# A change to a kernel

A Trainium2 kernel in raw Bass. Each change is traced through the code before it is run; then its result is given, and at the end why.

## The inputs

The reference program's inputs, by name, type and shape:

~~~text
L0_attn_x: float32 [8, 1024, 256]
L0_attn_Wq: float32 [256, 256]
L0_attn_bq: float32 [256]
L0_attn_Wk: float32 [256, 256]
L0_attn_bk: float32 [256]
L0_attn_Wv: float32 [256, 256]
L0_attn_bv: float32 [256]
L0_attn_Wo: float32 [256, 256]
L0_attn_bo: float32 [256]
L0_ffn_wqkv: float32 [2, 256, 1536]
L0_ffn_q_scale: float32 [2, 64]
L0_ffn_k_scale: float32 [2, 64]
L0_ffn_wo: float32 [2, 512, 256]
L0_ffn_ln_g: float32 [2, 256]
L0_ffn_ln_b: float32 [2, 256]
L0_ffn_w1: float32 [2, 256, 1364]
L0_ffn_b1: float32 [2, 1364]
L0_ffn_w2: float32 [2, 682, 256]
L0_ffn_b2: float32 [2, 256]
L0_c: float32 [8, 256]
L0_wmod: float32 [256, 1536]
~~~

## The kernel

This version passes the check below. Parts that the changes do not touch are left out, as marked.

~~~python
from contextlib import ExitStack
from functools import partial
import numpy as np
import concourse.bass as bass
from concourse import mybir
F32 = mybir.dt.float32
BF16 = mybir.dt.bfloat16
I32 = mybir.dt.int32
ALU = mybir.AluOpType
ACT = mybir.ActivationFunctionType
AX = mybir.AxisListType
P = 128
D = 256
KC = D // P
STREAMS = 2
AH, AD = 16, 16
AG = P // AD
QUARTERS = 4
AV = AD + 1
DEPTH, LH, LD = 2, 8, 64
INNER = LH * LD
PAIRS = LH // 2
LV = LD + 1
HID = 682
HC = -(-HID // P)
LAST = HID - (HC - 1) * P
WINDOW = 128
MASKED = -1e30
EPS_LN, EPS_DEN = 1e-5, 1e-6
MAGIC = float(0x5F3759DF)
FILLS_A = [("z", 0), ("qk", 1), ("v", 2), ("phi", 3),
           ("score0", 1), ("score1", 0), ("score2", 3), ("score3", 1), ("num", 2), ("kv", 0),
           ("o", 3), ("wo", 1)]
FILLS_L = [("x", 1), ("k", 3), ("q", 2), ("v", 0), ("qT", 1), ("kT", 0),
           ("sim0", 1), ("sim1", 2), ("p0", 0), ("sim2", 1), ("p1", 0), ("sim3", 2), ("p2", 0), ("o0", 3),
           ("p3", 0), ("o1", 3), ("o", 0), ("wo", 1), ("z", 2), ("ag0", 3), ("ag1", 0), ("ag2", 1), ("w2", 2)]
def bank_turns():
    turn, count = {}, [0] * 4
    for key, bank in [(("A", k), b) for k, b in FILLS_A] + [((l, k), b) for l in range(DEPTH) for k, b in FILLS_L]:
        turn[key] = (bank, count[bank])
        count[bank] += 1
    return turn, count
TURN, FILLS = bank_turns()
STEPS_A = ["norm_a", "turn_z_a", "project_a", "turn_phi", "scores", "numerators", "turn_o_a", "out_a", "modulate"]
ATTEND_BESIDE_FFN = [
    (0, "turn_q"), (0, "turn_k"), (0, "sim0"), (1, "norm"), (0, "sim1"), (0, "pair0"), (1, "turn_z"), (0, "pair1"),
    (1, "widen0"), (0, "pair2"), (1, "widen1"), (0, "pair3"), (1, "widen2"), (1, "narrow"), (1, "turn_x"),
    (1, "project_k"), (0, "last_pair"), (1, "project_q"), (0, "turn_o"), (1, "project_v"), (0, "project_o")]
TO_ATTENTION = ("turn_x", "project_k", "project_q", "project_v")
def issue_order():
    order = [(s, step, 0) for step in STEPS_A for s in range(STREAMS)]
    order += [(0, step, 0) for step in TO_ATTENTION]
    for l in range(DEPTH):
        for a in range(STREAMS):
            other, lo = 1 - a, l if a == 1 else l - 1
            for who, step in ATTEND_BESIDE_FFN:
                if who == 0:
                    order.append((a, step, l))
                elif step in TO_ATTENTION:
                    if lo + 1 < DEPTH:
                        order.append((other, step, lo + 1))
                elif lo >= 0:
                    order.append((other, step, lo))
    order += [(1, step, DEPTH - 1) for who, step in ATTEND_BESIDE_FFN if who == 1 and step not in TO_ATTENTION]
    return order
ORDER = issue_order()
CHAIN = 100
def adaln_block(nc, x, waT, woaT, ba, bo, wqkv, qs, ks, wo, ln_g, ln_b, w1, b1, w2, b2, cT, wmod,
                rotary, ident, causal, blockdiag, window, out):
    B = cT.shape[1]
    STREAM_TILES = out.shape[1]
    ROUNDS = B // STREAMS
    TILES = STREAM_TILES // ROUNDS
    mod_dram = nc.dram_tensor("mod_rows", (B, 6 * D), F32, kind="Internal").ap()
    with ExitStack() as ctx:
        def sb(name, shape, dt=F32):
            return ctx.enter_context(nc.sbuf_tensor(name, shape, dt))
        def sem(name):
            return ctx.enter_context(nc.semaphore(name))
        def each(make, name, *a):
            return [make(f"{name}_{s}", *a) for s in range(STREAMS)]
        WA = sb("WA", [P, KC, 3 * D])
        WOA = sb("WOA", [P, KC, D])
        WQKV = sb("WQKV", [P, DEPTH, KC, 3 * INNER])
        WO = sb("WO", [P, DEPTH, INNER // P, D])
        W1 = sb("W1", [P, DEPTH, KC, 2 * HID])
        W2 = sb("W2", [P, DEPTH, HC, D])
        BA = sb("BA", [P, 3 * D])
        BO = sb("BO", [P, D])
        B2 = sb("B2", [P, DEPTH * D])
        B1 = sb("B1", [P, DEPTH * 2 * HC])
        LN = sb("LN", [P, 2 * DEPTH * KC])
        ROT = sb("ROT", [P, DEPTH, TILES, 2, 2, LD])
        IDENT = sb("IDENT", [P, P])
        IDENTB = sb("IDENTB", [P, P], BF16)
        CAUSAL = sb("CAUSAL", [P, P])
        ZERO = sb("ZERO", [P, 1])
        BLOCKDIAG = sb("BLOCKDIAG", [P, AH * AV])
        WINDOWB = sb("WINDOWB", [P, 2, 2 * 2 * WINDOW], BF16)
        xin = each(sb, "xin", [P, D])
        x1 = each(sb, "x1", [P, D])
        xl = each(sb, "xl", [P, D])
        mod = each(sb, "mod", [P, 4 * D])
        modT = each(sb, "modT", [P, 2 * KC])
        state = each(sb, "state", [P, AH * AV])
        tailcol = each(sb, "tailcol", [P, DEPTH])
        tailrow = each(sb, "tailrow", [1, DEPTH, P])
        qT = each(sb, "qT", [P, 2, PAIRS, P])
        kprev = each(sb, "kprev", [P, DEPTH, PAIRS, P])
        vprev = each(sb, "vprev", [P, DEPTH, LH, LV])
        st = each(sb, "st", [P, 2, 6])
        mv = each(sb, "mv", [P, 2])
        rs = each(sb, "rs", [P, 4, 2 * LH])
        z = each(sb, "z", [P, D])
        zT = each(sb, "zT", [P, KC, P + 1])
        v1 = each(sb, "v1", [P, AH, AV])
        vw = each(sb, "vw", [P, LH, LV])
        mx = each(sb, "mx", [P, 2, LH])
        rd = each(sb, "rd", [P, 2, AH])
        xs2 = each(sb, "xs2", [P, P])
        spare = each(sb, "spare", [P, 1])
        y = each(sb, "y", [P, D])
        SCRATCH = 5632
        scratch = each(sb, "scratch", [P, SCRATCH])
        def carve(at, *shape):
            n = int(np.prod(shape))
            assert at + n <= SCRATCH
            names = " ".join("abcd"[:len(shape)])
            sizes = dict(zip("bcd", shape[1:]))
            return [t[:, at:at + n].rearrange(f"p ({names}) -> p {names}", **sizes) for t in scratch]
        qkb = carve(0, 2 * AH, AD)
        ex = carve(512, 2 * AH, AD)
        below = carve(1024, 2 * AH, AD)
        spreadq = carve(0, KC, AG, P)
        t0 = carve(0, AH * AV)
        phi = carve(2048, 2, D)
        phiT = carve(2560, 2, KC, P)
        sm = carve(3072, AH, P)
        oa = carve(5120, AH, AD)
        oaT = carve(5376, KC, P)
        sq = carve(0, 2, LH, LD)
        rot1 = carve(1024, 2, LH, LD)
        rot2 = carve(2048, 2, LH, LD)
        qk = carve(3072, 2, PAIRS, P)
        kT = carve(4608, PAIRS, P)
# ... lines 146 to 152 left out
        bank = [[ctx.enter_context(nc.psum_tensor(f"bank_{s}_{b}", [P, 512], F32)) for b in range(4)]
# ... lines 154 to 163 left out
        chain = each(sem, "vector_chain")
        z_ready = each(sem, "z_ready")
        exp_ready, below_ready, phi_ready, state_ready, x1_ready, xl_ready, y_ready, y_stored = (
            each(sem, "exp_ready"), each(sem, "below_ready"), each(sem, "phi_ready"), each(sem, "state_ready"),
            each(sem, "x1_ready"), each(sem, "xl_ready"), each(sem, "y_ready"), each(sem, "y_stored"))
        squares_ready = each(sem, "squares_ready")
        q_ready, ksum_ready, knorm_ready, k_ready = (
            each(sem, "q_ready"), each(sem, "ksum_ready"), each(sem, "knorm_ready"), each(sem, "k_ready"))
        negmax_ready = each(sem, "negmax_ready")
        kv_moved = each(sem, "kv_moved")
        tail_read, tail_saved, shifted = each(sem, "tail_read"), each(sem, "tail_saved"), each(sem, "shifted")
        tail_used = each(sem, "tail_used")
        gelu_ready = each(sem, "gelu_ready")
        xb_ready = each(sem, "xb_ready")
        def held(s, key):
            return bank[s][TURN[key][0]]
        def wait_free(eng, s, n, key):
            b, turn = TURN[key]
            eng.wait_ge(drained[s][b], n[s] * FILLS[b] + turn)
        def wait_filled(eng, s, n, key):
            b, turn = TURN[key]
            eng.wait_ge(filled[s][b], n[s] * FILLS[b] + (turn + 1))
        def wait_drained(eng, s, n, key):
            b, turn = TURN[key]
            eng.wait_ge(drained[s][b], n[s] * FILLS[b] + (turn + 1))
        def fill(s, key):
            return filled[s][TURN[key][0]]
        def drain(s, key):
            return drained[s][TURN[key][0]]
        WEIGHT_LOADS = 8 + 5 * DEPTH + 5
        NCONST = 12
        WM = [ROT[:, l].rearrange("p t q f d -> p (t q f d)")[:, 0:6 * D] for l in range(DEPTH)]
# ... lines 196 to 201 left out
        def own(eng, value, most):
            copies = []
            for s in range(STREAMS):
                reg = eng.alloc_register(f"stream_{s}_{nc.next_id()}")
                eng.reg_mov(reg, value)
                copies.append(eng.snap(reg, min_val=0, max_val=most))
            return copies
        def issue(steps):
            for s, step, l in ORDER:
                if step in steps:
                    steps[step](s, l)
        block = ctx.enter_context(nc.Block())
        @block.sync
        def _(sp):
            count = [0]
            def load(dst, src):
                sp.dma_start(dst, src).then_inc(weights_loaded, 16)
                count[0] += 1
# ... lines 220 to 249 left out
            with sp.Fori(0, ROUNDS) as j:
                with sp.Fori(0, TILES) as i:
                    n, i = own(sp, j * TILES + i, STREAM_TILES - 1), own(sp, i, TILES - 1)
                    def prefetch(s, l):
                        sp.wait_ge(x1_ready[s], n[s] + 1)
                        sp.dma_start(xin[s][:], x[s, bass.ds(n[s] + 1, 1)].rearrange("o p d -> (o p) d")).then_inc(xin_loaded[s], 16)
                    def last_token(s, l):
                        if l == 0:
                            sp.wait_ge(tails_zeroed[s], j + 1)
                            sp.wait_ge(tail_saved[s], j * (TILES * 16 * DEPTH) + i[s] * (16 * DEPTH))
                            sp.wait_ge(z_ready[s], n[s] * 3 + 1)
                        else:
                            sp.wait_ge(z_ready[s], n[s] * 3 + (1 + l))
                            sp.wait_ge(tail_saved[s], n[s] * (16 * DEPTH) + 16 * l)
                        sp.dma_start(xs2[s][0:1, :], tailrow[s][:, l]).then_inc(tail_read[s], 16)
                    def shift_tokens(s, l):
                        wait_drained(sp, s, n, (l, "wo"))
                        sp.dma_start(xs2[s][1:P, :], xl[s][0:P - 1, P:D]).then_inc(shifted[s], 16)
                        sp.wait_ge(tail_read[s], n[s] * (16 * DEPTH) + 16 * (l + 1))
                        sp.dma_start(tailrow[s][:, l], xl[s][P - 1:P, P:D]).then_inc(tail_saved[s], 16)
                    def store(s, l):
                        if l == DEPTH - 1:
                            sp.wait_ge(y_ready[s], n[s] + 1)
                            sp.dma_start(out[s, bass.ds(n[s], 1)].rearrange("o p d -> (o p) d"), y[s][:]).then_inc(y_stored[s], 16)
# ... lines 274 to 279 left out
        def _(pe):
            def project(s, n, key, lhsT, rhs, cols, rows=P):
                wait_free(pe, s, n, key)
                for c in range(len(lhsT)):
                    mm = nc.tensor.matmul(held(s, key)[0:rows, 0:cols], lhsT[c], rhs[c],
                                          start=(c == 0), stop=(c == len(lhsT) - 1))
                mm.then_inc(fill(s, key), 1)
            def turn(s, n, key, blocks):
                wait_free(pe, s, n, key)
                for k, b in enumerate(blocks):
                    mm = nc.tensor.transpose(held(s, key)[:, k * P:(k + 1) * P], b, IDENT[:])
                mm.then_inc(fill(s, key), 1)
            def halves(t):
                return [t[:, c * P:(c + 1) * P] for c in range(KC)]
# ... lines 294 to 303 left out
            with pe.Fori(0, ROUNDS) as j:
                with pe.Fori(0, TILES) as i:
                    n, i = own(pe, j * TILES + i, STREAM_TILES - 1), own(pe, i, TILES - 1)
                    def a_turn_z(s, l):
                        pe.wait_ge(z_ready[s], n[s] * 3 + 1)
                        turn(s, n, ("A", "z"), halves(z[s]))
                    def a_project(s, l):
                        wait_drained(pe, s, n, ("A", "z"))
                        h = [zT[s][:, c, 0:P] for c in range(KC)]
                        project(s, n, ("A", "qk"), h, [WA[:, c, 0:2 * D] for c in range(KC)], 2 * D)
                        project(s, n, ("A", "v"), h, [WA[:, c, 2 * D:] for c in range(KC)], D)
                    def a_turn_phi(s, l):
                        pe.wait_ge(phi_ready[s], n[s] + 1)
                        turn(s, n, ("A", "phi"), [phi[s][:, q, c * P:(c + 1) * P] for q in range(2) for c in range(KC)])
                    def a_scores(s, l):
                        wait_drained(pe, s, n, ("A", "phi"))
                        for m in range(QUARTERS):
                            key = ("A", f"score{m}")
                            wait_free(pe, s, n, key)
                            c, g = m // 2, m % 2 * (AG // 2)
                            if c == 0:
                                for who in (spread_by_scalar, spread_by_vector):
                                    pe.wait_ge(who[s], n[s] * 2 + (m % 2 + 1))
                            nc.tensor.matmul(held(s, key)[:], phiT[s][:, 1, c], spreadq[s][:, c, g:g + AG // 2].rearrange("p g t -> p (g t)"),
                                             start=True, stop=True).then_inc(fill(s, key), 1)
# ... lines 329 to 351 left out
                    def a_turn_o(s, l):
                        wait_drained(pe, s, n, ("A", "num"))
                        flat = oa[s].rearrange("p h d -> p (h d)")
                        turn(s, n, ("A", "o"), halves(flat))
                    def a_out(s, l):
                        wait_drained(pe, s, n, ("A", "o"))
                        project(s, n, ("A", "wo"), [oaT[s][:, c] for c in range(KC)], [WOA[:, c] for c in range(KC)], D)
                    def turn_x(s, l):
                        if l == 0:
                            pe.wait_ge(xl_ready[s], n[s] + 1)
                        else:
                            wait_drained(pe, s, n, (l - 1, "w2"))
                        turn(s, n, (l, "x"), halves(xl[s]))
                    def project_qkv(key, s, l):
                        wait_drained(pe, s, n, (l, "x"))
                        xs = [zT[s][:, c, 0:P] for c in range(KC)]
                        k = "qkv".index(key)
                        project(s, n, (l, key), xs, [WQKV[:, l, c, k * INNER:(k + 1) * INNER] for c in range(KC)], INNER)
                    def turn_q(s, l):
                        pe.wait_ge(q_ready[s], n[s] * DEPTH + (l + 1))
                        turn(s, n, (l, "qT"), [qk[s][:, 0, p] for p in range(PAIRS)])
                    def turn_k(s, l):
                        pe.wait_ge(k_ready[s], n[s] * DEPTH + (l + 1))
                        turn(s, n, (l, "kT"), [qk[s][:, 1, p] for p in range(PAIRS)])
# ... lines 376 to 390 left out
                    def turn_p(p, s, l):
                        wait_drained(pe, s, n, (l, f"sim{p}"))
                        turn(s, n, (l, f"p{p}"), [pr[s][:, p % 2, k] for k in range(4)])
# ... lines 394 to 407 left out
                    def pair(p, s, l):
                        turn_p(p, s, l)
                        if p + 2 < PAIRS:
                            sim(p + 2, s, l)
                        if p >= 1:
                            weigh_v(p - 1, s, l)
                    def turn_o(s, l):
                        wait_drained(pe, s, n, (l, "o1"))
                        turn(s, n, (l, "o"), [on[s][:, c] for c in range(INNER // P)])
                    def project_o(s, l):
                        wait_drained(pe, s, n, (l, "o"))
                        project(s, n, (l, "wo"), [oT[s][:, c] for c in range(INNER // P)], [WO[:, l, c] for c in range(INNER // P)], D)
                    def turn_z(s, l):
                        pe.wait_ge(z_ready[s], n[s] * 3 + (2 + l))
                        turn(s, n, (l, "z"), halves(z[s]))
                    def widen(m, s, l):
# ... lines 424 to 426 left out
                        for k in range(2):
                            rows = LAST if 2 * m + k == HC - 1 else P
                            for g in range(2):
                                at = g * HID + (2 * m + k) * P
# ... lines 431 to 435 left out
                    def narrow(s, l):
                        key = (l, "w2")
                        wait_free(pe, s, n, key)
                        for m in range(HC):
                            if m % 2 == 0:
                                wait_drained(pe, s, n, (l, f"ag{m // 2}"))
                            rows = LAST if m == HC - 1 else P
                            mm = nc.tensor.matmul(held(s, key)[:, 0:D], hid[s][0:rows, m], W2[0:rows, l, m],
                                                  start=(m == 0), stop=(m == HC - 1))
                        mm.then_inc(fill(s, key), 1)
# ... lines 446 to 456 left out
        def _(act):
# ... lines 458 to 462 left out
            def copy(dst, src):
                return nc.scalar.activation(dst, src, ACT.Copy)
            with act.Fori(0, ROUNDS) as j:
# ... lines 466 to 474 left out
                with act.Fori(0, TILES) as i:
                    n, i = own(act, j * TILES + i, STREAM_TILES - 1), own(act, i, TILES - 1)
                    def affine_z(s, key, scale, bias):
                        wait_filled(act, s, n, key)
                        for c in range(KC):
                            ins = nc.scalar.activation(zT[s][:, c, 0:P], held(s, key)[:, c * P:(c + 1) * P], ACT.Identity,
                                                       scale=scale[c], bias=bias[c])
                        ins.then_inc(drain(s, key), 1)
                    def a_h(s, l):
                        affine_z(s, ("A", "z"), [modT[s][:, KC + c:KC + c + 1] for c in range(KC)],
                                 [modT[s][:, c:c + 1] for c in range(KC)])
                    def a_exp(s, l):
                        act.wait_ge(below_ready[s], n[s] + 1)
                        nc.scalar.activation(ex[s][:], below[s][:], ACT.Exp).then_inc(exp_ready[s], 1)
                    def a_phiT(s, l):
                        key = ("A", "phi")
                        wait_filled(act, s, n, key)
                        copy(phiT[s].rearrange("p q c t -> p (q c t)"), held(s, key)[:]).then_inc(drain(s, key), 1)
                        wait_drained(act, s, n, key)
                        for g in range(0, AG, 2):
                            ins = nc.scalar.activation(spreadq[s][:, :, g], phiT[s][:, 0], ACT.Copy, scale=BLOCKDIAG[:, g * AV:g * AV + 1])
                            if g % (AG // 2) == AG // 2 - 2:
                                ins.then_inc(spread_by_scalar[s], 1)
                    def a_oT(s, l):
                        wait_filled(act, s, n, ("A", "o"))
                        copy(oaT[s].rearrange("p c t -> p (c t)"), held(s, ("A", "o"))[:, 0:D]).then_inc(drain(s, ("A", "o")), 1)
                    def shift_x(s, l):
                        key = (l, "x")
                        wait_filled(act, s, n, key)
                        copy(zT[s][:, 1, 0:1], tailcol[s][:, l:l + 1]).then_inc(tail_used[s], 1)
                        copy(zT[s][:, 0, 0:P], held(s, key)[:, 0:P])
                        copy(zT[s][:, 1, 1:P + 1], held(s, key)[:, P:2 * P])
                        act.wait_ge(tail_used[s], n[s] * DEPTH + (l + 1))
                        copy(tailcol[s][:, l:l + 1], held(s, key)[:, 2 * P - 1:2 * P]).then_inc(drain(s, key), 1)
                    def squares(q, s, l):
                        key = (l, "qk"[q])
                        wait_filled(act, s, n, key)
                        nc.scalar.activation(sq[s][:, q].rearrange("p h d -> p (h d)"), held(s, key)[:],
                                             ACT.Square).then_inc(squares_ready[s], 1)
                    def keep_v(s, l):
                        wait_filled(act, s, n, (l, "v"))
                        act.wait_ge(kv_moved[s], n[s] * (2 * DEPTH) + 2 * l)
                        copy(vw[s][:, :, 0:LD], held(s, (l, "v"))[:].rearrange("p (h d) -> p h d", h=LH)).then_inc(drain(s, (l, "v")), 1)
                    def turned(name, s, l):
                        dst = {"kT": kT, "o": oT}[name]
                        wait_filled(act, s, n, (l, name))
                        copy(dst[s].rearrange("p a t -> p (a t)"), held(s, (l, name))[:]).then_inc(drain(s, (l, name)), 1)
                    def turned_q(s, l):
                        wait_filled(act, s, n, (l, "qT"))
                        for e in range(2):
                            rows = slice(e * LD, (e + 1) * LD)
                            ins = copy(qT[s][rows, e].rearrange("p a t -> p (a t)"), held(s, (l, "qT"))[rows])
                        ins.then_inc(drain(s, (l, "qT")), 1)
                    def probs(p, s, l):
                        key = (l, f"sim{p}")
                        act.wait_ge(negmax_ready[s], n[s] * (PAIRS * DEPTH) + (PAIRS * l + p + 1))
                        for e in range(2):
                            h = 2 * p + e
                            ins = nc.scalar.activation(pr[s][:, p % 2, 2 * e:2 * e + 2].rearrange("p a t -> p (a t)"),
                                                       held(s, key)[:, e * 2 * WINDOW:(e + 1) * 2 * WINDOW], ACT.Exp,
                                                       scale=rs[s][:, 3, h:h + 1], bias=mx[s][:, 1, h:h + 1])
                        ins.then_inc(drain(s, key), 1)
                    def turned_p(p, s, l):
                        key = (l, f"p{p}")
                        wait_filled(act, s, n, key)
                        copy(pT[s][:, p % 2].rearrange("p a t -> p (a t)"), held(s, key)[:]).then_inc(drain(s, key), 1)
                    def pair(p, s, l):
                        if p % 2 == 1:
                            turned_p(p, s, l)
                        if p + 2 < PAIRS:
                            probs(p + 2, s, l)
                    def affine(s, l):
                        g = (l * 2) * KC
                        affine_z(s, (l, "z"), [LN[:, g + c:g + c + 1] for c in range(KC)],
                                 [LN[:, g + KC + c:g + KC + c + 1] for c in range(KC)])
                    def gelus(pair, s, l):
                        for m in (2 * pair, 2 * pair + 1):
                            key = (l, f"ag{m // 2}")
                            if m % 2 == 0:
                                wait_filled(act, s, n, key)
                            rows = LAST if m == HC - 1 else P
                            b = (l * 2 + 1) * HC + m
                            at = (2 * (m % 2) + 1) * P
                            nc.scalar.activation(gl[s][0:rows, m], held(s, key)[0:rows, at:at + P], ACT.Gelu,
                                                 bias=B1[0:rows, b:b + 1]).then_inc(gelu_ready[s], 1)
                    steps = {"turn_z_a": a_h, "project_a": a_exp, "turn_phi": a_phiT, "turn_o_a": a_oT,
                             "turn_x": shift_x, "project_q": partial(squares, 0), "project_k": partial(squares, 1),
                             "project_v": keep_v, "turn_q": turned_q, "turn_k": partial(turned, "kT"),
                             "turn_o": partial(turned, "o"), "turn_z": affine}
                    steps.update({f"sim{p}": partial(probs, p) for p in range(2)})
                    steps.update({f"pair{p}": partial(pair, p) for p in range(PAIRS)})
                    steps.update({f"widen{m}": partial(gelus, m) for m in range(HC // 2)})
                    issue(steps)
        @block.vector
        def _(dve):
            V = nc.vector
            V.memset(ZERO[:], 0.0).then_inc(consts_ready, 1)
            for s in range(STREAMS):
                V.memset(kprev[s][:], 0.0).then_inc(consts_ready, 1)
                V.memset(vprev[s][:], 0.0).then_inc(consts_ready, 1)
                V.memset(v1[s][:], 1.0).then_inc(consts_ready, 1)
                V.memset(vw[s][:], 1.0).then_inc(consts_ready, 1)
            dve.wait_ge(modrow_full, 3)
            for k in range(6):
                src = bank[0][k // 2][0:B, (k % 2) * D:(k % 2 + 1) * D]
                dst = modrow[:, k * D:(k + 1) * D]
                if k in (0, 3):
                    V.tensor_copy(dst, src).then_inc(modrow_ready, 1)
                elif k in (1, 4):
                    V.tensor_scalar(dst, src, 1.0, None, ALU.add).then_inc(modrow_ready, 1)
                else:
                    before = 3 * (k // 3)
                    if k == 5:
                        dve.wait_ge(modrow_ready, 5)
                    V.tensor_scalar(modtmp[:, 0:D], src, 0.0, 2.0, ALU.is_ge, ALU.mult).then_inc(gate_step, 1)
                    V.tensor_scalar(modtmp[:, D:2 * D], src, -1.0, 0.25, ALU.mult, ALU.max).then_inc(gate_step, 1)
                    dve.wait_ge(gate_step, before + 2)
                    V.tensor_tensor(modtmp[:, D:2 * D], src, modtmp[:, D:2 * D], ALU.max).then_inc(gate_step, 1)
                    dve.wait_ge(gate_step, before + 3)
                    V.scalar_tensor_tensor(out=dst, in0=modtmp[:, 0:D], scalar=-1.0, in1=modtmp[:, D:2 * D],
                                           op0=ALU.add, op1=ALU.mult).then_inc(modrow_ready, 1)
            dve.wait_ge(weights_loaded, 16 * WEIGHT_LOADS)
            V.tensor_copy(IDENTB[:], IDENT[:]).then_inc(consts_ready, 1)
            V.tensor_copy(WINDOWB[:].rearrange("p f n -> p (f n)"), windowf).then_inc(consts_ready, 1)
            dve.wait_ge(consts_ready, 11)
            dve.wait_ge(mod_stored, 16)
            for s in range(STREAMS):
                ins = V.memset(qT[s][:], 0.0)
            ins.then_inc(consts_ready, 1)
            dve.wait_ge(factors_ready, 4 * DEPTH)
            dve.wait_ge(consts_ready, NCONST)
            with dve.Fori(0, ROUNDS) as j:
                for s in range(STREAMS):
                    V.memset(state[s][:], 0.0).then_inc(state_zeroed[s], 1)
                    dve.wait_ge(tail_saved[s], j * (16 * DEPTH * TILES))
                    V.memset(tailcol[s][:], 0.0)
                    V.memset(tailrow[s][:], 0.0).then_inc(tails_zeroed[s], 1)
                with dve.Fori(0, TILES) as i:
                    n, i = own(dve, j * TILES + i, STREAM_TILES - 1), own(dve, i, TILES - 1)
                    links = [0] * STREAMS
                    def link(s, ins):
                        links[s] += 1
                        ins.then_inc(chain[s], 1)
                        dve.wait_ge(chain[s], n[s] * CHAIN + links[s])
                    def rsqrt(s, k, floor=None, eps=None):
                        v, r, t = (rs[s][:, a, 0:k] for a in range(3))
                        link(s, V.tensor_scalar(t.bitcast(I32), v.bitcast(I32), 1, None, ALU.logical_shift_right))
                        link(s, V.tensor_scalar(r.bitcast(I32), t.bitcast(I32), -1.0, MAGIC, ALU.mult, ALU.add))
                        for _ in range(3):
                            link(s, V.tensor_tensor(t, r, r, ALU.mult))
                            link(s, V.scalar_tensor_tensor(out=t, in0=t, scalar=-0.5, in1=v, op0=ALU.mult, op1=ALU.mult))
                            link(s, V.scalar_tensor_tensor(out=r, in0=t, scalar=1.5, in1=r, op0=ALU.add, op1=ALU.mult))
                    def normalise(s, parts):
                        for k, part in enumerate(parts):
                            ins = V.bn_stats(st[s][:, k], part)
                        link(s, ins)
                        V.memset(spare[s][:], 0.0)
                        link(s, V.bn_aggr(mv[s][:], st[s][:, 0:len(parts)].rearrange("p a b -> p (a b)")))
                        link(s, V.tensor_scalar(rs[s][:, 0, 0:1], mv[s][:, 1:2], EPS_LN, None, ALU.add))
                        rsqrt(s, 1)
                        at = 0
                        for part in parts:
                            w = part.shape[1]
                            ins = V.tensor_scalar(z[s][:, at:at + w], part, mv[s][:, 0:1], rs[s][:, 1, 0:1],
                                                  ALU.subtract, ALU.mult)
                            at += w
                        return ins
                    def a_norm(s, l):
                        dve.wait_ge(xin_loaded[s], n[s] * 16 + 16)
                        normalise(s, [xin[s][:]]).then_inc(z_ready[s], 1)
                    def a_bias(s, l):
                        wait_filled(dve, s, n, ("A", "qk"))
                        V.tensor_tensor(qkb[s].rearrange("p h d -> p (h d)"), held(s, ("A", "qk"))[:], BA[:, 0:2 * D],
                                        ALU.add).then_inc(drain(s, ("A", "qk")), 1)
                        wait_drained(dve, s, n, ("A", "qk"))
                        V.tensor_scalar(below[s][:], qkb[s][:], 0.0, None, ALU.min).then_inc(below_ready[s], 1)
                        wait_filled(dve, s, n, ("A", "v"))
                        V.tensor_tensor(v1[s][:, :, 0:AD], held(s, ("A", "v"))[:, 0:D].rearrange("p (h d) -> p h d", h=AH),
                                        BA[:, 2 * D:].rearrange("p (h d) -> p h d", h=AH), ALU.add).then_inc(drain(s, ("A", "v")), 1)
                    def a_phi(s, l):
                        dve.wait_ge(exp_ready[s], n[s] + 1)
                        V.scalar_tensor_tensor(out=phi[s].rearrange("p q (h d) -> p (q h) d", d=AD), in0=qkb[s][:], scalar=0.0,
                                               in1=ex[s][:], op0=ALU.max, op1=ALU.add).then_inc(phi_ready[s], 1)
                    def a_spread(s, l):
                        wait_drained(dve, s, n, ("A", "phi"))
                        for g in range(1, AG, 2):
                            ins = V.tensor_scalar(spreadq[s][:, :, g], phiT[s][:, 0], BLOCKDIAG[:, g * AV:g * AV + 1], None, ALU.mult)
                            if g % (AG // 2) == AG // 2 - 1:
                                ins.then_inc(spread_by_vector[s], 1)
                    def a_mask(s, l):
                        for m in range(QUARTERS):
                            key = ("A", f"score{m}")
                            wait_filled(dve, s, n, key)
                            per = AH // QUARTERS
                            V.tensor_tensor(sm[s][:, m * per:(m + 1) * per], held(s, key)[:].rearrange("p (h t) -> p h t", h=per),
                                            CAUSAL[:].unsqueeze(1).to_broadcast((P, per, P)), ALU.mult).then_inc(drain(s, key), 1)
                    def a_divide(s, l):
                        key = ("A", "num")
                        wait_filled(dve, s, n, key)
                        num = held(s, key)[:, 0:AH * AV].rearrange("p (h d) -> p h d", h=AH)
                        link(s, V.tensor_scalar(rd[s][:, 0].unsqueeze(2), num[:, :, AD:AV], EPS_DEN, None, ALU.add))
                        link(s, V.reciprocal(rd[s][:, 1], rd[s][:, 0]))
                        V.tensor_tensor(oa[s][:], num[:, :, 0:AD], rd[s][:, 1].unsqueeze(2).to_broadcast((P, AH, AD)),
                                        ALU.mult).then_inc(drain(s, key), 1)
                        key = ("A", "kv")
                        wait_filled(dve, s, n, key)
                        V.tensor_tensor(t0[s][:], held(s, key)[:, 0:AH * AV], BLOCKDIAG[:], ALU.mult).then_inc(drain(s, key), 1)
                        wait_drained(dve, s, n, key)
                        V.tensor_tensor(state[s][:], state[s][:], t0[s][:], ALU.add).then_inc(state_ready[s], 1)
                    def a_add(s, l):
                        key = ("A", "wo")
                        wait_filled(dve, s, n, key)
                        dve.wait_ge(mod_loaded[s], j * 32 + 32)
                        V.tensor_tensor(t0[s][:, 0:D], held(s, key)[:, 0:D], BO[:], ALU.add).then_inc(drain(s, key), 1)
                        wait_drained(dve, s, n, key)
                        link(s, V.tensor_tensor(t0[s][:, 0:D], t0[s][:, 0:D], mod[s][:, 0:D], ALU.mult))
                        V.tensor_tensor(x1[s][:], t0[s][:, 0:D], xin[s][:], ALU.add).then_inc(x1_ready[s], 1)
                    def modulate(s, l):
                        dve.wait_ge(x1_ready[s], n[s] + 1)
                        link(s, normalise(s, [x1[s][:]]))
                        link(s, V.tensor_tensor(z[s][:], z[s][:], mod[s][:, 2 * D:3 * D], ALU.mult))
                        V.tensor_tensor(xl[s][:], z[s][:], mod[s][:, D:2 * D], ALU.add).then_inc(xl_ready[s], 1)
                    def rotate(q, s, l):
                        key = (l, "qk"[q])
                        got = held(s, key)[:]
                        factor = [ROT[:, l, bass.ds(i[s], 1), q, f] for f in range(2)]
                        dve.wait_ge(squares_ready[s], n[s] * (2 * DEPTH) + (2 * l + 2 - q))
                        V.tensor_tensor(rot1[s][:, q], got.rearrange("p (h d) -> p h d", h=LH),
                                        factor[0].to_broadcast((P, LH, LD)), ALU.mult)
                        V.tensor_tensor(rot2[s][:, q].rearrange("p h (b d) -> p h b d", b=2),
                                        got.rearrange("p (h b d) -> p h b d", h=LH, b=2)[:, :, ::-1],
                                        factor[1].rearrange("p o (b d) -> p o b d", b=2).to_broadcast((P, LH, 2, LD // 2)),
                                        ALU.mult).then_inc(drain(s, key), 1)
                        if q == 0:
                            wait_drained(dve, s, n, key)
                            V.tensor_tensor(qk[s][:, 0].rearrange("p a t -> p (a t)"), rot1[s][:, 0].rearrange("p h d -> p (h d)"),
                                            rot2[s][:, 0].rearrange("p h d -> p (h d)"), ALU.add).then_inc(q_ready[s], 1)
                            link(s, V.tensor_reduce(rs[s][:, 0], sq[s].rearrange("p q h d -> p (q h) d"), AX.X, ALU.add))
                            link(s, V.tensor_scalar(rs[s][:, 0], rs[s][:, 0], 1e-24, None, ALU.max))
                            rsqrt(s, 2 * LH)
                            V.tensor_scalar(rs[s][:, 3, 0:LH], rs[s][:, 1, 0:LH], 8.0, None, ALU.mult).then_inc(knorm_ready[s], 1)
                    def rowmax(p, s, l):
                        key = (l, f"sim{p}")
                        wait_filled(dve, s, n, key)
                        if p == 0:
                            dve.wait_ge(knorm_ready[s], n[s] * DEPTH + (l + 1))
                        heads = slice(2 * p, 2 * p + 2)
                        link(s, V.tensor_reduce(mx[s][:, 0, heads], held(s, key)[:].rearrange("p (e t) -> p e t", e=2),
                                                AX.X, ALU.max))
                        V.scalar_tensor_tensor(out=mx[s][:, 1, heads], in0=mx[s][:, 0, heads], scalar=-1.0,
                                               in1=rs[s][:, 3, heads], op0=ALU.mult, op1=ALU.mult).then_inc(negmax_ready[s], 1)
                    def turned_p(p, s, l):
                        key = (l, f"p{p}")
                        wait_filled(dve, s, n, key)
                        V.tensor_copy(pT[s][:, p % 2].rearrange("p a t -> p (a t)"), held(s, key)[:]).then_inc(drain(s, key), 1)
                    def pair(p, s, l):
                        if p % 2 == 0:
                            turned_p(p, s, l)
                        if p + 2 < PAIRS:
                            rowmax(p + 2, s, l)
                        if p == 2:
                            divide(0, s, l)
                    def divide(half, s, l):
                        key = (l, f"o{half}")
                        wait_filled(dve, s, n, key)
                        o = held(s, key)[:, 0:4 * LV].rearrange("p (h d) -> p h d", h=4)
                        link(s, V.reciprocal(rd[s][:, 0, 0:4].unsqueeze(2), o[:, :, LD:LV]))
                        V.tensor_tensor(on[s].rearrange("p c t -> p (c t)")[:, half * 4 * LD:(half + 1) * 4 * LD].rearrange("p (h d) -> p h d", h=4),
                                        o[:, :, 0:LD], rd[s][:, 0, 0:4].unsqueeze(2).to_broadcast((P, 4, LD)),
                                        ALU.mult).then_inc(drain(s, key), 1)
                    def add_attention(s, l):
                        wait_filled(dve, s, n, (l, "wo"))
                        V.tensor_tensor(xl[s][:], xl[s][:], held(s, (l, "wo"))[:, 0:D], ALU.add).then_inc(drain(s, (l, "wo")), 1)
                    def norm(s, l):
                        wait_drained(dve, s, n, (l, "wo"))
                        dve.wait_ge(tail_read[s], n[s] * (16 * DEPTH) + 16 * (l + 1))
                        dve.wait_ge(shifted[s], n[s] * (16 * DEPTH) + 16 * (l + 1))
                        normalise(s, [xl[s][:, 0:P], xs2[s][:]]).then_inc(z_ready[s], 1)
                    def gates(m, s, l):
                        key = (l, f"ag{m}")
                        dve.wait_ge(gelu_ready[s], n[s] * (HC * DEPTH) + (l * HC + 2 * m + 2))
                        for k in (2 * m, 2 * m + 1):
                            rows = LAST if k == HC - 1 else P
                            b = (l * 2) * HC + k
                            at = 2 * (k % 2) * P
                            ins = V.scalar_tensor_tensor(out=hid[s][0:rows, k], in0=held(s, key)[0:rows, at:at + P],
                                                         scalar=B1[0:rows, b:b + 1], in1=gl[s][0:rows, k],
                                                         op0=ALU.add, op1=ALU.mult)
                        ins.then_inc(drain(s, key), 1)
                    def add_ffn(s, l):
                        wait_filled(dve, s, n, (l, "w2"))
                        dve.wait_ge(xb_ready[s], n[s] * DEPTH + (l + 1))
                        dve.wait_ge(tail_saved[s], n[s] * (16 * DEPTH) + 16 * (l + 1))
                        V.tensor_tensor(xl[s][:], xb[s][:], held(s, (l, "w2"))[:, 0:D], ALU.add).then_inc(drain(s, (l, "w2")), 1)
                        if l == DEPTH - 1:
                            finish(s)
                    def finish(s):
                        wait_drained(dve, s, n, (DEPTH - 1, "w2"))
                        dve.wait_ge(y_stored[s], n[s] * 16)
                        link(s, V.tensor_tensor(y[s][:], xl[s][:], mod[s][:, 3 * D:], ALU.mult))
                        V.tensor_tensor(y[s][:], y[s][:], x1[s][:], ALU.add).then_inc(y_ready[s], 1)
                    def project_a(s, l):
                        a_bias(s, l)
                        a_phi(s, l)
                    steps = {"norm_a": a_norm, "project_a": project_a, "turn_phi": a_spread, "scores": a_mask, "numerators": a_divide,
                             "out_a": a_add, "modulate": modulate,
                             "project_q": partial(rotate, 0), "project_k": partial(rotate, 1),
                             "last_pair": partial(divide, 1), "project_o": add_attention, "norm": norm, "narrow": add_ffn}
                    steps.update({f"sim{p}": partial(rowmax, p) for p in range(2)})
                    steps.update({f"pair{p}": partial(pair, p) for p in range(PAIRS)})
                    steps.update({f"widen{m}": partial(gates, m) for m in range(HC // 2)})
                    issue(steps)
                    assert links == [CHAIN] * STREAMS, links
        @block.gpsimd
        def _(pool):
            G = nc.gpsimd
            pool.wait_ge(consts_ready, NCONST)
            pool.wait_ge(rotary_loaded, 16 * DEPTH)
            pool.wait_ge(weights_loaded, 16 * WEIGHT_LOADS)
            for l in range(DEPTH):
                for q in range(2):
                    for f in range(2):
                        fac = ROT[:, l, :, q, f].rearrange("p t (b d) -> p t b d", b=2)
                        sc = scales[:, l, q].rearrange("p (b d) -> p b d", b=2)
                        if f == 1:
                            sc = sc[:, ::-1]
                        G.tensor_tensor(fac, fac, sc.unsqueeze(1).to_broadcast((P, TILES, 2, LD // 2)), ALU.mult).then_inc(factors_ready, 1)
            with pool.Fori(0, ROUNDS) as j:
                with pool.Fori(0, TILES) as i:
                    n, i = own(pool, j * TILES + i, STREAM_TILES - 1), own(pool, i, TILES - 1)
                    def rotate_k(s, l):
                        wait_drained(pool, s, n, (l, "k"))
                        k = qk[s][:, 1].rearrange("p a t -> p (a t)")
                        G.tensor_tensor(k, rot1[s][:, 1].rearrange("p h d -> p (h d)"), rot2[s][:, 1].rearrange("p h d -> p (h d)"),
                                        ALU.add).then_inc(ksum_ready[s], 1)
                        pool.wait_ge(ksum_ready[s], n[s] * DEPTH + (l + 1))
                        pool.wait_ge(knorm_ready[s], n[s] * DEPTH + (l + 1))
                        k = k.rearrange("p (h d) -> p h d", h=LH)
                        G.tensor_tensor(k, k, rs[s][:, 1, LH:2 * LH].unsqueeze(2).to_broadcast((P, LH, LD)), ALU.mult).then_inc(k_ready[s], 1)
                    def move_kv(s, l):
                        wait_filled(pool, s, n, (l, "o1"))
                        G.tensor_tensor(kprev[s][:, l], kT[s][:], ZERO[:].unsqueeze(2).to_broadcast((P, PAIRS, P)),
                                        ALU.add).then_inc(kv_moved[s], 1)
                        G.tensor_scalar(vprev[s][:, l], vw[s][:], 1.0, 0.0, ALU.mult, ALU.add).then_inc(kv_moved[s], 1)
                    def add_b2(s, l):
                        wait_drained(pool, s, n, (l, "wo"))
                        G.tensor_tensor(xb[s][:], xl[s][:], B2[:, l * D:(l + 1) * D], ALU.add).then_inc(xb_ready[s], 1)
                    issue({"project_k": rotate_k, "last_pair": move_kv, "project_o": add_b2})
def kernel(**inputs):
    import concourse.bacc as bacc
    from concourse.bass_utils import run_bass_kernel_spmd
    def of(name):
        return np.ascontiguousarray(inputs[name])
    x = of("L0_attn_x")
    B, N, _ = x.shape
    R, T = B // STREAMS, N // P
# ... lines 831 to 835 left out
    t = np.arange(N, dtype=f4)
    freqs = (t[:, None] * inv_freq[None, :]).astype(f4).astype(np.float64)
    base = ((half + f4(0.4 * LD)) / f4(1.4 * LD)).astype(np.float64)
    power = (t.astype(np.float64) - N // 2) / float(WINDOW // 2)
    scale = base[None, :] ** power[:, None]
    cos, sin = np.cos(freqs), np.sin(freqs)
    rot = np.empty((N, 2, 2, LD), f4)
# ... lines 843 to 848 left out
    for g in range(AG):
        blockdiag[g * AD:(g + 1) * AD, :, g] = 1.0
    prev = np.where(r[None, :] >= r[:, None], 0.0, MASKED)
    this = np.where(r[None, :] <= r[:, None], 0.0, MASKED)
    window = np.empty((P, 2, 2, 2, WINDOW), f4)
    window[:, 0, :, 0] = MASKED
    window[:, 1, :, 0] = prev[:, None, :]
    window[:, :, :, 1] = this[:, None, None, :]
    def columns(v, chunks):
        return v.reshape(v.shape[0], v.shape[1], chunks, P).transpose(3, 0, 1, 2).reshape(P, -1)
    b1 = np.zeros((DEPTH, 2, HC * P), f4)
    b1[:, :, 0:HID] = of("L0_ffn_b1").reshape(DEPTH, 2, HID)
    arrays = {
        "x": xt,
        "waT": np.concatenate([of(f"L0_attn_W{k}").T for k in "qkv"], axis=1),
        "woaT": of("L0_attn_Wo").T,
        "ba": np.concatenate([of(f"L0_attn_b{k}") for k in "qkv"])[None],
        "bo": of("L0_attn_bo")[None],
        "wqkv": of("L0_ffn_wqkv"), "qs": of("L0_ffn_q_scale"), "ks": of("L0_ffn_k_scale"), "wo": of("L0_ffn_wo"),
        "ln_g": columns(np.stack([of("L0_ffn_ln_g"), of("L0_ffn_ln_b")], axis=1), KC), "ln_b": of("L0_ffn_ln_b"),
        "w1": of("L0_ffn_w1"), "b1": columns(b1, HC), "w2": of("L0_ffn_w2"), "b2": of("L0_ffn_b2").reshape(1, -1),
        "cT": of("L0_c").T, "wmod": of("L0_wmod"),
        "rotary": rot, "ident": np.eye(P, dtype=f4), "causal": (r[:, None] <= r[None, :]).astype(f4),
        "blockdiag": blockdiag.reshape(P, -1), "window": window.reshape(P, -1),
    }
    arrays = {f"in_{k}": np.ascontiguousarray(v) for k, v in arrays.items()}
    nc = bacc.Bacc("TRN2", target_bir_lowering=False, num_devices=1)
    args = [nc.dram_tensor(k, v.shape, mybir.dt.from_np(v.dtype), kind="ExternalInput").ap() for k, v in arrays.items()]
    out = nc.dram_tensor("out_x", (STREAMS, R * T, P, D), F32, kind="ExternalOutput").ap()
# ... lines 878 to 881 left out
~~~

## The check

Each version is built for the chip and then run in the instruction-level simulator with its race detector on. The run must end, and the outputs must be finite and agree with the reference within bounds. A version can fail by a data race, a semaphore race, a deadlock, NaN or inf, wrong values, a read of memory that it has not written, or a refusal by the build. The simulator fills memory that was never written with NaN and refuses most reads of bytes that still belong to an earlier tile.

## Change 1, to the kernel above

~~~diff
--- before.py
+++ after.py
@@ -64,7 +64,7 @@
     order += [(1, step, DEPTH - 1) for who, step in ATTEND_BESIDE_FFN if who == 1 and step not in TO_ATTENTION]
     return order
 ORDER = issue_order()
-CHAIN = 100
+CHAIN = 116
 def adaln_block(nc, x, waT, woaT, ba, bo, wqkv, qs, ks, wo, ln_g, ln_b, w1, b1, w2, b2, cT, wmod,
                 rotary, ident, causal, blockdiag, window, out):
     B = cT.shape[1]
@@ -616,22 +616,32 @@
                         links[s] += 1
                         ins.then_inc(chain[s], 1)
                         dve.wait_ge(chain[s], n[s] * CHAIN + links[s])
-                    def rsqrt(s, k, floor=None, eps=None):
-                        v, r, t = (rs[s][:, a, 0:k] for a in range(3))
+                    def first_guess(s, k0, k1):
+                        v, r, t = (rs[s][:, a, k0:k1] for a in range(3))
                         link(s, V.tensor_scalar(t.bitcast(I32), v.bitcast(I32), 1, None, ALU.logical_shift_right))
                         link(s, V.tensor_scalar(r.bitcast(I32), t.bitcast(I32), -1.0, MAGIC, ALU.mult, ALU.add))
+                    def rsqrt(s, k0, k1):
+                        first_guess(s, k0, k1)
+                        v, r, t = (rs[s][:, a, k0:k1] for a in range(3))
                         for _ in range(3):
                             link(s, V.tensor_tensor(t, r, r, ALU.mult))
                             link(s, V.scalar_tensor_tensor(out=t, in0=t, scalar=-0.5, in1=v, op0=ALU.mult, op1=ALU.mult))
                             link(s, V.scalar_tensor_tensor(out=r, in0=t, scalar=1.5, in1=r, op0=ALU.add, op1=ALU.mult))
-                    def normalise(s, parts):
+                    def normalise(s, parts, between=None):
                         for k, part in enumerate(parts):
+                            if k == 1:
+                                between()
                             ins = V.bn_stats(st[s][:, k], part)
                         link(s, ins)
                         V.memset(spare[s][:], 0.0)
                         link(s, V.bn_aggr(mv[s][:], st[s][:, 0:len(parts)].rearrange("p a b -> p (a b)")))
-                        link(s, V.tensor_scalar(rs[s][:, 0, 0:1], mv[s][:, 1:2], EPS_LN, None, ALU.add))
-                        rsqrt(s, 1)
+                        v, r, t, minus_half_v = (rs[s][:, a, 0:1] for a in range(4))
+                        V.tensor_scalar(minus_half_v, mv[s][:, 1:2], EPS_LN, -0.5, ALU.add, ALU.mult)
+                        link(s, V.tensor_scalar(v, mv[s][:, 1:2], EPS_LN, None, ALU.add))
+                        first_guess(s, 0, 1)
+                        for _ in range(3):
+                            link(s, V.tensor_scalar(t, r, r, minus_half_v, ALU.mult, ALU.mult))
+                            link(s, V.tensor_scalar(r, t, 1.5, r, ALU.add, ALU.mult))
                         at = 0
                         for part in parts:
                             w = part.shape[1]
@@ -697,10 +707,11 @@
                     def rotate(q, s, l):
                         key = (l, "qk"[q])
                         got = held(s, key)[:]
+                        wait_filled(dve, s, n, key)
                         factor = [ROT[:, l, bass.ds(i[s], 1), q, f] for f in range(2)]
-                        dve.wait_ge(squares_ready[s], n[s] * (2 * DEPTH) + (2 * l + 2 - q))
                         V.tensor_tensor(rot1[s][:, q], got.rearrange("p (h d) -> p h d", h=LH),
                                         factor[0].to_broadcast((P, LH, LD)), ALU.mult)
+                        dve.wait_ge(squares_ready[s], n[s] * (2 * DEPTH) + (2 * l + 2 - q))
                         V.tensor_tensor(rot2[s][:, q].rearrange("p h (b d) -> p h b d", b=2),
                                         got.rearrange("p (h b d) -> p h b d", h=LH, b=2)[:, :, ::-1],
                                         factor[1].rearrange("p o (b d) -> p o b d", b=2).to_broadcast((P, LH, 2, LD // 2)),
@@ -709,15 +720,17 @@
                             wait_drained(dve, s, n, key)
                             V.tensor_tensor(qk[s][:, 0].rearrange("p a t -> p (a t)"), rot1[s][:, 0].rearrange("p h d -> p (h d)"),
                                             rot2[s][:, 0].rearrange("p h d -> p (h d)"), ALU.add).then_inc(q_ready[s], 1)
-                            link(s, V.tensor_reduce(rs[s][:, 0], sq[s].rearrange("p q h d -> p (q h) d"), AX.X, ALU.add))
-                            link(s, V.tensor_scalar(rs[s][:, 0], rs[s][:, 0], 1e-24, None, ALU.max))
-                            rsqrt(s, 2 * LH)
-                            V.tensor_scalar(rs[s][:, 3, 0:LH], rs[s][:, 1, 0:LH], 8.0, None, ALU.mult).then_inc(knorm_ready[s], 1)
+                        heads = slice(q * LH, (q + 1) * LH)
+                        link(s, V.tensor_reduce(rs[s][:, 0, heads], sq[s][:, q], AX.X, ALU.add))
+                        link(s, V.tensor_scalar(rs[s][:, 0, heads], rs[s][:, 0, heads], 1e-24, None, ALU.max))
+                        rsqrt(s, q * LH, (q + 1) * LH)
+                        if q == 0:
+                            link(s, V.tensor_scalar(rs[s][:, 3, 0:LH], rs[s][:, 1, 0:LH], 8.0, None, ALU.mult))
+                        else:
+                            V.memset(spare[s][:], 0.0).then_inc(knorm_ready[s], 1)
                     def rowmax(p, s, l):
                         key = (l, f"sim{p}")
                         wait_filled(dve, s, n, key)
-                        if p == 0:
-                            dve.wait_ge(knorm_ready[s], n[s] * DEPTH + (l + 1))
                         heads = slice(2 * p, 2 * p + 2)
                         link(s, V.tensor_reduce(mx[s][:, 0, heads], held(s, key)[:].rearrange("p (e t) -> p e t", e=2),
                                                 AX.X, ALU.max))
@@ -748,8 +761,9 @@
                     def norm(s, l):
                         wait_drained(dve, s, n, (l, "wo"))
                         dve.wait_ge(tail_read[s], n[s] * (16 * DEPTH) + 16 * (l + 1))
-                        dve.wait_ge(shifted[s], n[s] * (16 * DEPTH) + 16 * (l + 1))
-                        normalise(s, [xl[s][:, 0:P], xs2[s][:]]).then_inc(z_ready[s], 1)
+                        def between():
+                            dve.wait_ge(shifted[s], n[s] * (16 * DEPTH) + 16 * (l + 1))
+                        normalise(s, [xl[s][:, 0:P], xs2[s][:]], between).then_inc(z_ready[s], 1)
                     def gates(m, s, l):
                         key = (l, f"ag{m}")
                         dve.wait_ge(gelu_ready[s], n[s] * (HC * DEPTH) + (l * HC + 2 * m + 2))
~~~

### Trace

1. The diff, hunk by hunk.
- `CHAIN` goes from 100 to 116; it touches `chain[s]` and the assert on `links`.
- `rsqrt` is split into `first_guess` and `rsqrt(s, k0, k1)` on columns `k0:k1` of `rs` rows 0 to 2.
- `normalise` gains `between()`, writes `rs[s][:, 3, 0:1]` as `minus_half_v`, and runs Newton steps of two `tensor_scalar` each.
- `rotate` gains `wait_filled`; the `squares_ready` wait moves below the `rot1` multiply; PSUM banks 3 (k) and 2 (q).
- The norm block of `rotate` runs per q on 8 columns; `knorm_ready` moves to a `spare` memset at q = 1.
- `rowmax` loses its `knorm_ready` wait.
- `norm` moves the `shifted` wait between the two `bn_stats`.

2. Link count. Old `normalise`: 1 + 1 + 1 + 11 = 14, four calls per tile (`a_norm`, `modulate`, two `norm`) = 56. `a_divide` 2, `a_add` 1, `modulate` 2, `finish` 1, `rotate` 13 × 2 = 26, `rowmax` 4 × 2 = 8, `divide` 2 × 2 = 4. Sum 100, the old constant. New `normalise`: 1 + 1 + 1 + 2 + 6 = 11, times 4 = 44. New `rotate`: q = 0 has 2 + 11 + 1 = 14, q = 1 has 13, 27 × 2 layers = 54. Sum 44 + 54 + 6 + 8 + 4 = 116. The assert holds; tile n waits for 116n + 1 up to 116n + 116.

3. Operands and arithmetic of the new `normalise`. `tensor_scalar(t, r, r, minus_half_v, mult, mult)` gives t = r·r·(−0.5v); `tensor_scalar(r, t, 1.5, r, add, mult)` gives (t + 1.5)·r. That is the same Newton step. Both pointer scalars are fp32 `[P, 1]` slices in SBUF from partition 0, so they share a dtype as required. `between` is called only at k == 1, and only `norm` passes two parts, with `between` supplied.

4. Is `minus_half_v` complete before its first read? Its write carries no increment. The Trainium skill, "VectorE: DVE Perf Modes", warns that a same-engine read-after-write of a pointer scalar is stale unless a semaphore or another DVE op lies between. Three linked instructions (`v`, two of `first_guess`) lie between, each waited on. `mv` is read after the `bn_aggr` link. The read sees the written value.

5. Does `minus_half_v` overwrite the head-0 scale that `probs` reads as `rs[s][:, 3, h:h + 1]`? `norm` starts with `wait_drained(l, "wo")`. That drain follows `project_o`, `turn_o`, `turn_p(0)` on PE, and `turn_p(0)` waits for the drain of `sim0`, which `probs(0)` increments. `a_norm` of tile n + 1 follows `norm` of tile n in DVE program order, so it is behind the same chain. The next `rotate(0)` rewrites columns 0:8 of row 3 before `rowmax`. No clash.

6. `shifted` moved. `bn_stats` on `xl[:, 0:P]` needs only the `wo` drain. The DMA reads `xl[0:P-1, P:D]` and writes `xs2[1:P]`; the `xs2` `bn_stats` stands after `between()`. For n = 0, l = 0 the wait is 16, for l = 1 it is 32, as before. Ordered.

7. PSUM access in `rotate`. Per tile, `project_k` comes before `project_q`. `squares_ready` for n = 0, l = 0: k increments to 1, q to 2; the waits are 2·0 + 2 − 1 = 1 and 2. Before the change both DVE reads of the bank waited on that count, so ACT's `Square` had finished first. Now:
- PE: `project(s, n, (l, "k"), ...)` ends with `mm.then_inc(fill(s, key), 1)`. Bank 3 fills before it are `phi`, `score2`, `o` (turns 0 to 2), so k is turn 3 and `filled[0][3]` reaches 4.
- ACT `squares`: `wait_filled` (≥ 4), then `activation(sq..., held(s, key)[:], ACT.Square)` reads all 512 columns, 128 partitions.
- DVE `rotate(1)`: `wait_filled` (≥ 4), then the `rot1` `tensor_tensor` reads `got`, the same whole bank.
Does anything else order the two reads? DVE's `squares_ready` wait now comes after `rot1`. ACT waits on nothing from DVE here. One increment releases both engines onto `bank[0][3]`, all four quadrants. The Trainium skill, "PSUM — Partial Sum Buffer", states that two different engines on one bank and quadrant at once raise a collision error, a ScalarE read against a VectorE read included, and that colliding readers mostly get wrong data. This is a PSUM bank conflict.

8. When and how often. `ORDER` puts `(0, "project_k", 0)` after the A steps and `(0, "turn_x", 0)`, so tile 0, stream 0, layer 0 meets it. `project_q` repeats it on bank 2: turns `v` 0, `num` 1, q 2, both engines released at `filled[0][2]` = 3. Every layer, stream and tile has the pair, up to the last tile at n·`FILLS[b]` + turn + 1. The drain is still sound: `rot2` follows the `squares_ready` wait, so PE's refill comes after ACT's read.

9. `rs` against GpSimd. `rotate_k` reads `rs[:, 1, 8:16]` after `knorm_ready` ≥ n·2 + l + 1. The increment rides the memset issued after the last link of `rsqrt(s, 8, 16)` was waited on, once per layer: values 1, 2 for tile 0. `rotate(0)` then writes columns 0:8 only, disjoint. The next write of columns 8:16 is the next layer's `rotate(1)`, behind `turn_k`, which waits on `k_ready`. Closed by `pe.wait_ge(k_ready...)`.

10. `sq` and `rot`. The reduce of `sq[:, q]` follows the `squares_ready` wait for that q. ACT's q `Square` writes `sq[:, 0]` (floats 0:512) while DVE may reduce `sq[:, 1]` (512:1024): disjoint. `rot1[:, q]` is written after `wait_filled` of the same fill that previously gated it through `squares`, so earlier scratch users stand behind the PE chain of that fill.

11. Removed `rowmax` wait. `rs[:, 3, 0:LH]` is now written under `link`, before `rowmax(0)` in DVE order; `probs` reads it behind `negmax_ready`. The link replaces the wait.

12. `spare` memsets: one in `normalise`, one in `rotate(1)`, same engine, never read, with linked instructions between each pair. No cycle arises: GpSimd's `knorm_ready` now arrives earlier and depends on no GpSimd result of this layer. `sim`, `weigh_v`, `a_numerators`, `widen` and part of `kernel` are left out; the diff does not alter them.

13. Weighing. Counts, values and SBUF orderings close. The one open fault is step 7: ACT's `Square` and DVE's `rot1` multiply read the same PSUM bank with no semaphore between them, on every schedule, first at tile 0, stream 0, layer 0, bank 3. The remaining doubt is whether the detector reports a read against a read. The forecast is a data race by PSUM bank conflict.

Verdict before the run: it fails with a data race (chance of passing: 17 in 100).

### Result

The version failed with a data race.

~~~text
PsumBankConflict: PSUM bank conflict (core 0): DVE READ(bank_0_3) and the earlier Activation READ(bank_0_3) both use PSUM bank 3, partitions 0-31, and nothing orders them: the earlier instruction is Activation instruction #28 and engine DVE is only synchronized with Activation instructions through #27.
Prior Instruction I-1488 : ACT Activation wait:S[filled_0_3]>=R[Activation_tmp_1485] out=[dt.float32@scratch_0_set+512:[[5632, 128], [1, 512]]] in=[dt.float32@bank_0_3_set:[[512, 128], [1, 512]], 0, 1, 0] func=ActivationFunctionType.Square  update:S[squares_ready_0]++1
Current Instruction I-2284 : DVE TensorTensor out=[dt.float32@scratch_0_set+1536:[[5632, 128], [1, 512]]] in=[dt.float32@bank_0_3_set:[[512, 128], [1, 512]], dt.float32@ROT_set:R[DVE_tmp_2291][[4096, 128], [0, 8], [1, 64]]] op=AluOpType.mult 
~~~

## Trying a fix

Step 7 found this fault. Activation #28 (I-1488) is the k `Square` released by `filled_0_3`; DVE I-2284 is the `rot1` multiply, synchronized only through #27. The `squares_ready` wait must again precede that multiply, which also cures q on bank 2.

~~~diff
--- before.py
+++ after.py
@@ -710,7 +710,7 @@
                         wait_filled(dve, s, n, key)
                         factor = [ROT[:, l, bass.ds(i[s], 1), q, f] for f in range(2)]
+                        dve.wait_ge(squares_ready[s], n[s] * (2 * DEPTH) + (2 * l + 2 - q))
                         V.tensor_tensor(rot1[s][:, q], got.rearrange("p (h d) -> p h d", h=LH),
                                         factor[0].to_broadcast((P, LH, LD)), ALU.mult)
-                        dve.wait_ge(squares_ready[s], n[s] * (2 * DEPTH) + (2 * l + 2 - q))
                         V.tensor_tensor(rot2[s][:, q].rearrange("p h (b d) -> p h b d", b=2),
                                         got.rearrange("p (h b d) -> p h b d", h=LH, b=2)[:, :, ::-1],
~~~

Both DVE reads of the bank now follow the completed `Square`, for k and q, in every layer, stream and tile. ACT's increment waits on nothing from this multiply, so no cycle arises, and the link total stays 116. The remaining risk is a fault hidden by the first one, in the `minus_half_v` slot, the split `rs` columns or the `knorm_ready` memset; each appears ordered by links or the PE chain, so a pass is likely. Chance of passing: 90 in 100.

The patched version passed the check.

The run confirms that the printed check passes with the moved wait, for k and q alike; the patched version was not run on a chip. The patch cures the fault and gives up the overlap of `rot1` with `Square`. The `wait_filled` that it keeps in `rotate` is now redundant, since `Square` had already waited for the same fill. The other hunks passed together; none was tested alone.

## Why change 1 failed

The deciding rule comes from the Trainium skill, "PSUM — Partial Sum Buffer": two engines on one bank and 32-partition quadrant at once collide, even if both only read. Before the change `dve.wait_ge(squares_ready[s], ...)` stood ahead of `rot1` and kept the two reads apart.

A run on a chip could go wrong too. That page reports error status 1004 and mostly wrong data for readers whose accesses overlap in time.

The trace in hindsight. Steps 7 and 8 decided it, and they hold. The result settles the doubt in step 13: the detector reports a read against a read. The bank 2 repeat from step 8 is not reported; the same moved wait covers it. The patched version keeps `CHAIN = 116` and builds, so the assert on `links` bears out the count of step 2. Step 10's claim about earlier scratch users leaned partly on left-out tile definitions and left-out PE steps.

To carry over. When a wait is moved below a PSUM read, check whether that wait kept another engine's read of the same bank and quadrant apart. A shared wait on the fill orders each reader after PE, but not the readers against each other.
